# A change to a kernel

A Trainium2 kernel in raw Bass. Each change is traced through the code before it is run; then its result is given, and at the end why.

## The inputs

From the reference program:

~~~python
kernel_name = 'mk_lm_tower_d2_tok_ids768_r4_d96c30'
~~~

The reference program's inputs, by name, type and shape:

~~~text
x: int32 [16, 256]
L0_tok_embedding: float32 [8000, 192]
L0_tok_pos_enc: float32 [256, 192]
L0_tok_ln_g: float32 [4, 192]
L0_tok_ln_b: float32 [4, 192]
L0_tok_Win: float32 [4, 384, 192]
L0_tok_b_in: float32 [4, 384]
L0_tok_convw: float32 [4, 192, 4]
L0_tok_convb: float32 [4, 192]
L0_tok_Wd: float32 [4, 192, 192]
L0_tok_bd: float32 [4, 192]
L0_tok_WB: float32 [4, 192, 192]
L0_tok_bB: float32 [4, 192]
L0_tok_WC: float32 [4, 192, 192]
L0_tok_bC: float32 [4, 192]
L0_tok_Wout: float32 [4, 192, 192]
L0_tok_bout: float32 [4, 192]
L0_attn_Wq: float32 [192, 768]
L0_attn_Wk: float32 [192, 768]
L0_attn_Wv: float32 [192, 384]
L0_attn_Wg: float32 [192, 384]
L0_attn_Wo: float32 [384, 192]
L0_attn_gn_weight: float32 [384]
L0_attn_gn_bias: float32 [384]
L0_ffn_slots: float32 [64, 192]
L0_ffn_scale: float32 [64]
L0_ffn_fc1_weight: float32 [64, 192, 768]
L0_ffn_fc1_bias: float32 [64, 768]
L0_ffn_fc2_weight: float32 [64, 768, 192]
L0_ffn_fc2_bias: float32 [64, 192]
L0_ffn_norm_weight: float32 [192]
L1_attn_qkv_w: float32 [576, 192]
L1_attn_qkv_b: float32 [576]
L1_attn_qkv_B: float32 [576, 192]
L1_attn_proj_w: float32 [192, 192]
L1_attn_proj_b: float32 [192]
L1_attn_proj_B: float32 [192, 192]
L1_ffn_fc1_w: float32 [768, 192]
L1_ffn_fc1_b: float32 [768]
L1_ffn_fc2_w: float32 [192, 768]
L1_ffn_fc2_b: float32 [192]
L1_ffn_gate_pair: float32 [6, 2, 192]
L1_ffn_atom_in_w: float32 [5, 768, 192]
L1_ffn_atom_in_b: float32 [5, 768]
L1_ffn_atom_out_w: float32 [5, 192, 768]
L1_ffn_atom_out_b: float32 [5, 192]
L1_ffn_balance_bias: float32 [6, 2]
~~~

## The kernel

This version passes the check below. Parts that the changes do not touch are left out, as marked.

~~~python
from contextlib import ExitStack
import concourse.bass as bass
import numpy as np
from concourse import mybir
F32 = mybir.dt.float32
I32 = mybir.dt.int32
ALU = mybir.AluOpType
ACT = mybir.ActivationFunctionType
AX_X = mybir.AxisListType.X
P = 128
B, S, D = 16, 256, 192
V = 8000
L = 4
TAPS = 4
HD = D // 2
TILES = B * S // P
GT = 4
NG = TILES // GT
GB = 2
N = GT * P
EPS = 1e-5
NVEC = 26
V_G, V_BT, V_BU, V_BV, V_CW, V_CB, V_BD, V_BB, V_BC = 0, 2, 4, 6, 8, 16, 18, 20, 22
# ... lines 24 to 28 left out
SLOTS, FF = 64, 768
FC = FF // P
RING = 4
H1, HD1 = 12, 16
# ... lines 33 to 35 left out
QT = HD
TH = QT // HD1
QC = H1 // TH
NCLS, NATOMS = 6, 5
CT_N = NCLS * B
def build(nc, A, out, slot_out):
    ctx = ExitStack()
    with ctx:
# ... lines 44 to 47 left out
        banks = ctx.enter_context(nc.psum_tensor("banks", [P, 8, 512], F32))
        X = sb("X", [P, TILES, D])
# ... lines 50 to 53 left out
        ident = sb("ident", [P, P])
# ... lines 55 to 62 left out
        hT = sb("hT", [HD, 2, N])
# ... lines 64 to 130 left out
        b2 = cw(SLOTS, D)
        slT = sb("slT", [HD, 2, SLOTS])
# ... lines 133 to 136 left out
        ca = carve(arena, 0)
        CT = ca(SLOTS, B * S)
        YT = ca(HD, 2, SLOTS, B)
        xw = [ca(P, GT, D) for _ in range(2)]
        tokn = ca(P, GT, D)
# ... lines 142 to 150 left out
        cmx = ca(P, GT)
        Cl = ca(P, GT, SLOTS)
        csum = ca(P, GT)
        crec = ca(P, GT)
        eT = ca(P, GT, SLOTS)
        yv = ca(SLOTS, GB, D)
        ca = carve(arena, B * S + 2 * SLOTS * B)
        y2all = ca(SLOTS, B, D)
        ys = [ca(HD, 2, B) for _ in range(2)]
        hraw = [ca(B, FF) for _ in range(2)]
# ... lines 161 to 168 stand in the diff
        wp1 = aw(HD, 2, D)
        qkb = aw(QT, 2 * QC)
        vb1 = aw(P, D)
        pb1 = aw(P, D)
        assert 2 * 2 * QC * QT + 4 * D + 2 * QC + 2 * D <= 3200
        da = carve(arena, 0)
        qkT = [[da(QT, N) for _ in range(2 * QC)] for _ in range(2)]
        va = [da(P, GT, H1 // 2, 3, HD1) for _ in range(2)]
        pT = [da(P, HG, 2, S) for _ in range(2)]
        probs = [da(P, HG, 2, S) for _ in range(2)]
# ... lines 179 to 231 left out
        s_tr = sem("transposed_in_psum")
        s_hT = sem("hT_evacuated")
# ... lines 234 to 249 left out
        s_qkp = sem("qk_in_psum")
# ... lines 251 to 275 left out
        s_tokn = sem("unit_tokens_ready")
        s_lt = sem("logits_in_psum")
        s_mx = sem("dispatch_max_ready")
        s_nmx = sem("dispatch_max_negated")
        s_E = sem("dispatch_exp_ready")
        s_cmx = sem("combine_max_ready")
        s_sub = sem("combine_shifted")
# ... lines 283 to 306 left out
        s_cp = sem("combine_operands_copied")
        s_y2 = sem("slot_outputs_ready")
        s_co = sem("mixture_out_in_psum")
# ... lines 310 to 313 left out
        s_jp = sem("shared_bank_filled")
        s_je = sem("shared_bank_emptied")
# ... lines 316 to 348 left out
        def wait(eng, s_, v):
            if not isinstance(v, int) or v > 0:
                eng.wait_ge(s_, v)
        def ln_stats(dve, q, t0, mul=1.0, add=EPS):
# ... lines 353 to 359 left out
            dve.tensor_scalar(vare[:, :], mv[:, :, 1], mul, add, ALU.mult, ALU.add).then_inc(s_var, 1)
# ... lines 361 to 363 left out
        def ln_apply(dve, q, t0, free=None):
            dve.wait_ge(s_rstd, q + 1)
            dve.wait_ge(*(free or (s_tr, q * 2)))
# ... lines 367 to 369 left out
        def transpose_group(pe, q, tq=None):
            pe.wait_ge(s_xn, (q + 1) * GT)
            pe.wait_ge(s_hT, (q if tq is None else tq) * 2)
            for k in range(2):
                for i in range(GT):
                    ins = pe.transpose(banks[0:HD, k, i * P:(i + 1) * P], xn[:, i, k * HD:(k + 1) * HD], ident[:, :])
                ins.then_inc(s_tr, 1)
# ... lines 377 to 381 left out
        NT = L * NG
# ... lines 383 to 401 left out
        Q_MIX = NT + NG
        AW = 6 * 16
        Q_ATT = Q_MIX + NG
        JOBS_FIRST = 2 + 2 * QC + GT + 2
# ... lines 406 to 413 left out
        def group_jobs(first, more, more2):
            jobs = {}
            for u in range(UN):
                if more and u % 2 == 0:
                    jobs[u, 0] = ("qk", u // 2)
                if more and u in (1, 5):
                    jobs[u, 0] = ("v", u // 4 * 2)
                    jobs[u, 1] = ("v", u // 4 * 2 + 1)
                if u == 3 and not first:
                    jobs[u, 1] = ("proj", 1)
                if u == 6:
                    jobs[u, 1] = ("proj", 0)
                if more2 and u == UN - 1:
# ... lines 427 to 432 stand in the diff
            body(0, 0, JOBS_FIRST, group_jobs(True, True, True))
            with eng.Fori(0, (NG - 4) // 2) as k:
                body(2 * k + 1, 1, base(2 * k + 1), group_jobs(False, True, True))
                body(2 * k + 2, 0, base(2 * k + 2), group_jobs(False, True, True))
            body(NG - 3, 1, base(NG - 3), group_jobs(False, True, True))
            body(NG - 2, 0, base(NG - 2), group_jobs(False, True, False))
            body(NG - 1, 1, base(NG - 1) - 2, group_jobs(False, False, False))
        JOBS_TAIL = JOBS_FIRST + JOBS * (NG - 1) - 1 - 2 + 2
        def run_mix(body):
            def run(eng):
                body(0, 0, True, False)
                with eng.Fori(0, (NG - 2) // 2) as k:
                    body(2 * k + 1, 1, True, True)
                    body(2 * k + 2, 0, True, True)
                body(NG - 1, 1, True, True)
                body(NG, 0, False, True)
            return run
        def more(i):
            return not isinstance(i, int) or i < NG - 1
        def run_slots(eng, body):
            for r in range(RING):
                body(r, r, 0)
            with eng.Fori(1, SLOTS // RING) as k:
# ... lines 456 to 465 stand in the diff
            for dst, name in ((slots, "slots"), (slot_scale, "slot_scale")):
                sp.dma_start(dst, A[name]).then_inc(s_sw, 16)
            sp.dma_start(vec[:, :, 0:V_NBD], A["vec"]).then_inc(s_vec, 16)
            sp.dma_start(win, A["win"][0]).then_inc(s_win, 16)
            sp.dma_start(pos[:, :, :], A["pos"]).then_inc(s_pos, 16)
            sp.dma_start(boutb, A["bout"].rearrange("(o l) d -> o l d", o=1).broadcast_to((P, L, D))).then_inc(s_vec, 16)
# ... lines 472 to 479 left out
            sp.dma_start(normw, A["normw"].rearrange("(o d) -> o d", o=1).broadcast_to((P, D))).then_inc(s_cw, 16)
# ... lines 481 to 493 left out
            for dst, name in ((vb1, "vb1"), (pb1, "pb1")):
                sp.dma_start(dst, A[name].rearrange("(o d) -> o d", o=1).broadcast_to((P, D))).then_inc(s_aw, 16)
# ... lines 496 to 499 left out
            sp.dma_start(b2f, A["b2f"].rearrange("(o d) -> o d", o=1).broadcast_to((P, D))).then_inc(s_fw, 16)
# ... lines 501 to 512 left out
            sp.dma_start(y2all, slot_out).then_inc(s_y2a, 16)
# ... lines 514 to 517 left out
            sp.wait_ge(s_je, JOBS_TAIL + 1)
# ... lines 519 to 521 left out
            with sp.Fori(0, NG) as g:
                sp.wait_ge(s_eres, 2 * g + 2)
                for t in range(GT):
                    lo = NCLS if t % 2 == 0 else 0
                    sp.dma_start(rows_out[lo:, bass.ds(g * GT + t, 1), :],
                                 X[lo:, bass.ds(g * GT + t, 1), :]).then_inc(s_out, 16)
# ... lines 528 to 532 left out
        def _(pool):
            pool.memset(ident[:, :], 0.0).then_inc(s_const, 1)
# ... lines 535 to 537 left out
            pool.affine_select(out=own_rows[:, :], in_=own_rows[:, :], compare_op=ALU.is_ge, fill=0.0, base=0,
                               pattern=[[-HD1, TH]], channel_multiplier=1).then_inc(s_const, 1)
            pool.wait_ge(s_const, 4)
            pool.affine_select(out=own_rows[:, :], in_=own_rows[:, :], compare_op=ALU.is_ge, fill=0.0, base=HD1 - 1,
                               pattern=[[HD1, TH]], channel_multiplier=-1).then_inc(s_const, 1)
# ... lines 543 to 555 left out
            def step(j, par, on):
                if 2 in on:
                    pool.wait_ge(s_hc, j - 1)
                    wait(pool, s_yp, j - 2)
                    pool.tensor_tensor(hsum, hc[:, 0, :], hc[:, 1, :], ALU.add).then_inc(s_hsum, 1)
                if isinstance(j, int) and j + 4 < NG:
                    gather(j + 4)
                if -2 in on:
# ... lines 564 to 570 left out
                    pool.tensor_tensor(xg, xg, bb, ALU.add).then_inc(s_bout, 1)
            run_tok(pool, step)
            def ret(g, cur, prev):
                if cur:
                    for h in range(H0):
                        for w in range(2):
                            n = 12 * g + 2 * h + w
                            pool.wait_ge(s_rot, 3 * n + 3)
                            pool.tensor_tensor(qk[w][h % 2], qk[w][h % 2], swp[w], ALU.add).then_inc(s_radd, 1)
# ... lines 580 to 595 left out
            def add_bias(g, q0, bias, done):
                pool.wait_ge(s_xn, GT * (q0 + g + 1))
                xg = X[:, bass.ds(g * GT, GT), :]
                pool.tensor_tensor(xg, xg, bias.rearrange("p (o d) -> p o d", o=1).broadcast_to((P, GT, D)),
                                   ALU.add).then_inc(done, 1)
            def separate_keys(U, u, par, keys_out):
                b, c = u // QG, u % QG
                first = c * HG % TH
                pool.wait_ge(s_je, keys_out)
                wait(pool, s_p1, HG * (U - 1))
                k = qkT[par][QC + c * HG // TH][:, b * S:(b + 1) * S]
                pool.tensor_tensor(kd[u % 2], k.rearrange("p (o s) -> p o s", o=1).broadcast_to((QT, HG, S)),
                                   own_rows[:, first:first + HG].rearrange("p (h o) -> p h o", o=1)
                                   .broadcast_to((QT, HG, S)), ALU.mult).then_inc(s_kd, 1)
# ... lines 610 to 643 left out
        def _(dve):
# ... lines 645 to 647 left out
            dve.tensor_tensor(tok_fix[:, :], tok_neg[:, :], tok_i[:, :], ALU.add).then_inc(s_fix, 1)
# ... lines 649 to 663 left out
            def scan_part(j):
# ... lines 665 to 671 left out
                dve.tensor_tensor_scan(hs.rearrange("p k n -> p (k n)"), dec.rearrange("p k n -> p (k n)"),
                                       inp.rearrange("p k n -> p (k n)"), 0.0, ALU.mult, ALU.add).then_inc(s_scan, 1)
# ... lines 674 to 677 left out
            def conv_part(j, par):
# ... lines 679 to 685 left out
                for k in range(2):
                    dve.tensor_scalar(ucv[k], u[:, k, :, 3:3 + S], col(V_CW + 2 * 3 + k), col(V_CB + k),
                                      ALU.mult, ALU.add).then_inc(s_conv, 1)
                for n, tap in enumerate((2, 1, 0)):
                    for k in range(2):
                        dve.wait_ge(s_conv, 8 * j + 2 * n + k + 1)
                        dve.scalar_tensor_tensor(ucv[k], u[:, k, :, tap:tap + S], col(V_CW + 2 * tap + k), ucv[k],
                                                 ALU.mult, ALU.add).then_inc(s_conv, 1)
            def residual_part(j):
# ... lines 695 to 699 left out
                for i in range(GT):
                    xt = X[:, bass.ds(j % NG * GT + i, 1), :].rearrange("p a d -> p (a d)")
                    dve.scalar_tensor_tensor(xt, banks[:, 2 + i // 2, (i % 2) * D:(i % 2 + 1) * D],
                                             ysum[:, i:i + 1], xt,
                                             ALU.mult, ALU.add).then_inc(s_res, 1)
            def step(j, par, on):
# ... lines 706 to 711 left out
                if -2 in on:
                    q = j + 2
                    if isinstance(q, int) and q < NG:
                        dve.wait_ge(s_gath[q], 16 * GT)
                        for b in range(GB):
                            xb = X[:, q * GT + 2 * b:q * GT + 2 * b + 2, :]
                            dve.tensor_tensor(xb, xb, pos[:, :, :], ALU.add).then_inc(s_emb, 1)
                        dve.wait_ge(s_emb, (q + 1) * GB)
# ... lines 720 to 724 left out
            def rotary(g, h, w):
# ... lines 726 to 729 left out
                dve.wait_ge(s_qkp, n + 1)
# ... lines 731 to 750 left out
            def gn_stats(g):
# ... lines 752 to 763 left out
                dve.tensor_tensor(gmv[:, :, 1], gmv[:, :, 1], gmsq, ALU.add).then_inc(s_gn, 1)
            def gn_var(g):
# ... lines 766 to 771 left out
                dve.scalar_tensor_tensor(gvar, gs[:, :, 1], EPS, gmsq, ALU.add, ALU.subtract).then_inc(s_gn, 1)
            def gn_apply(g):
# ... lines 774 to 786 left out
                for c in range(NCH):
                    for b in range(GB):
                        n = 2 * c + b
                        dve.tensor_scalar(ng[:, c, b * S:(b + 1) * S], oT[:, c, b * S:(b + 1) * S], gsc[:, n:n + 1],
                                          gbi[:, n:n + 1], ALU.mult, ALU.add).then_inc(s_gn, 1)
# ... lines 792 to 794 left out
            def ret_residual(g):
                dve.wait_ge(s_rop, g + 1)
                for i in range(2):
                    xt = X[:, bass.ds(g * GT + 2 * i, 2), :]
                    dve.tensor_tensor(xt, banks[:, i, 0:2 * D].rearrange("p (t d) -> p t d", t=2), xt,
                                      ALU.add).then_inc(s_rres, 1)
# ... lines 801 to 825 left out
            def shift_logits(g):
                dve.wait_ge(s_lt, 2 * g + 1)
                dve.reduce_max(mx, banks[0:SLOTS, 2, :].rearrange("p (b t) -> p b t", b=GB), AX_X).then_inc(s_mx, 1)
                dve.wait_ge(s_mx, g + 1)
                wait(dve, s_E, 2 * g)
                dve.tensor_scalar(nmx, mx, -1.0, None, ALU.mult).then_inc(s_nmx, 1)
                dve.wait_ge(s_lt, 2 * g + 2)
# ... lines 833 to 836 left out
                dve.tensor_tensor(Cl, lg, per_tile(cmx, SLOTS), ALU.subtract).then_inc(s_sub, 1)
# ... lines 838 to 841 left out
            def weighted_norm(i, par):
# ... lines 843 to 845 left out
                for t in range(GT):
                    xt = X[:, bass.ds(i * GT + t, 1), :].rearrange("p a d -> p (a d)")
# ... lines 848 to 862 left out
            def unit_tokens(i, par):
                dve.wait_ge(s_rn, i + 1)
                dve.wait_ge(s_tr, 2 * (Q_MIX + i))
                for t in range(GT):
                    dve.tensor_scalar(tokn[:, t, :], xw[par][:, t, :], rn[:, t:t + 1], None, ALU.mult).then_inc(s_tokn, 1)
# ... lines 868 to 895 left out
            def bias_fc1(n, r):
                dve.wait_ge(s_ht, n + 1)
                wait(dve, s_gl, n - 1)
                dve.tensor_tensor(hb[r % 2].rearrange("p (c b) -> p c b", c=FC),
                                  banks[:, 4 + r % 2, 0:FC * B].rearrange("p (c b) -> p c b", c=FC),
                                  b1[:, bass.ds(n, 1), :].rearrange("p o c -> p c o").broadcast_to((P, FC, B)),
                                  ALU.add).then_inc(s_hb, 1)
            def slot(n, r, k):
                if not isinstance(n, int) or n >= 1:
                    bias_fc1(n - 1, (r - 1) % RING)
                dve.wait_ge(s_fc1, n + 1)
                wait(dve, s_ht, n - 1)
                dve.tensor_copy(hraw[r % 2], banks[0:B, 2 * (r % 2):2 * (r % 2) + 2, :].rearrange("p a n -> p (a n)")
# ... lines 909 to 933 stand in the diff
            def norm_apply(g, *free):
                ln_apply(dve, Q_ATT + g, g * GT, free)
            def att_residual(g, b, n):
                job_wait(n)
                dve.wait_ge(s_pb, g + 1)
                xt = X[:, bass.ds(g * GT + 2 * b, 2), :]
                dve.tensor_tensor(xt, banks[:, 6, 0:2 * D].rearrange("p (t d) -> p t d", t=2), xt,
                                  ALU.add).then_inc(s_je, 1)
# ... lines 942 to 945 left out
            def att(g, par, base, jobs):
                for u in range(UN):
# ... lines 948 to 967 left out
                    if u == 2 and (UN - 1, 1) in jobs:
                        norm_stats(g + 2)
                    if u == 4 and (UN - 1, 1) in jobs:
                        norm_apply(g + 2, s_jp, base)
            dve.wait_ge(s_cres, 2 * NG)
            for v in va:
                dve.memset(v[:, :, :, 1, :], 0.0).then_inc(s_da, 1)
            norm_stats(0)
# ... lines 976 to 986 stand in the diff
            def ffn_norm(g):
                ln_stats(dve, Q_FFN + g, g * GT)
                if isinstance(g, int) and g == 0:
                    ln_apply(dve, Q_FFN, 0, (s_jp, JOBS_TAIL))
                else:
                    ln_apply(dve, Q_FFN + g, g * GT, (s_tr, 2 * (Q_ATT + g)))
# ... lines 993 to 1027 left out
            def class_out():
                for a in range(NATOMS):
# ... lines 1030 to 1032 left out
                    for k in range(2):
                        dve.tensor_scalar(classes(cand[1 - role][:, k, :], which),
                                          banks[0:HD, 6 + a % 2, k * w:(k + 1) * w].rearrange("p (n b) -> p n b", b=B),
                                          atom_b2[:, a, k:k + 1], None, ALU.add).then_inc(s_cand, 1)
                for r in range(2):
                    dve.wait_ge(s_candT, 1)
                    wait(dve, s_fin, r)
                    dve.scalar_tensor_tensor(fin[r], banks[0:CT_N, 7, r * D:(r + 1) * D], pick[:, r:r + 1],
                                             fin[0] if r else cls_x, ALU.mult, ALU.add).then_inc(s_fin, 1)
            def ffn(g, par, cur, prev):
                if cur and not (isinstance(g, int) and g == NG - 1):
                    ffn_norm(g + 1)
                if prev:
                    dve.wait_ge(s_f2, g)
                    dve.wait_ge(s_b2f, g)
                    for i in range(2):
                        xt = X[:, bass.ds((g - 1) * GT + 2 * i, 2), :]
                        dve.tensor_tensor(xt, banks[:, 6 + i, 0:2 * D].rearrange("p (t d) -> p t d", t=2), xt,
                                          ALU.add).then_inc(s_eres, 1)
# ... lines 1052 to 1056 left out
            dve.wait_ge(s_je, JOBS_TAIL + 1)
# ... lines 1058 to 1061 left out
        def _(act):
# ... lines 1063 to 1065 left out
            act.activation(slT[:, :, :], banks[0:HD, 0, 0:2 * SLOTS].rearrange("p (k s) -> p k s", k=2),
                           ACT.Identity).then_inc(s_slT, 1)
# ... lines 1068 to 1071 left out
            def step(j, par, on):
                if 0 in on:
                    if not isinstance(j, int) or j >= 2:
                        act.wait_ge(s_conv, 8 * (j - 1))
                    for k in range(2):
                        act.wait_ge(s_uvp, 4 * j + k + 1)
                        act.activation(upad[par][:, k, :, TAPS - 1:],
                                       banks[0:HD, 4 + k, :].rearrange("p (b t) -> p b t", b=GB),
                                       ACT.Identity, bias=col(j // NG, V_BU + k), scale=1.0).then_inc(s_uve, 1)
                    if not isinstance(j, int) or j >= 2:
                        act.wait_ge(s_wop, j - 1)
                    for k in range(2):
                        act.wait_ge(s_uvp, 4 * j + k + 3)
                        act.activation(sv[par][:, k, :], banks[0:HD, 6 + k, :], ACT.Sigmoid,
                                       bias=col(j // NG, V_BV + k), scale=1.0).then_inc(s_uve, 1)
                if -1 in on:
                    q = j + 1
                    act.wait_ge(s_uvp, 4 * q)
                    for k in range(2):
                        act.wait_ge(s_tr, 2 * q + k + 1)
                        act.activation(hT[:, k, :], banks[0:HD, k, :], ACT.Identity,
                                       bias=col(q // NG, V_BT + k), scale=col(q // NG, V_G + k)).then_inc(s_hT, 1)
                if 1 in on:
                    q = j - 1
                    for n, (dst, c, free) in enumerate(((dec, V_NBD, s_scan), (Bs, V_BB, s_inp), (Cs, V_BC, s_hc))):
                        act.wait_ge(free, q)
                        for k in range(2):
                            act.wait_ge(s_zp, 6 * q + 2 * n + k + 1)
                            act.activation(dst[:, k, :], banks[0:HD, 4 + (2 * n + k) % 4, :],
                                           ACT.Sigmoid if n == 0 else ACT.Identity,
                                           bias=col(q // NG, c + k), scale=-1.0 if n == 0 else 1.0).then_inc(s_ze, 1)
            run_tok(act, step)
            def plain_hT(q, free, value):
                act.wait_ge(free, value)
                for k in range(2):
                    act.wait_ge(s_tr, 2 * q + k + 1)
                    act.activation(hT[:, k, :], banks[0:HD, k, :], ACT.Identity).then_inc(s_hT, 1)
            def ret(g, cur, prev):
# ... lines 1110 to 1112 left out
                for i in range(GT):
                    act.wait_ge(s_vgp, 7 * g + i + 1)
                    act.activation(vt[:, i, :], banks[:, 4, 0:HV], ACT.Identity).then_inc(s_vge, 1)
                act.wait_ge(s_ng, g)
                for c in range(NCH):
                    act.wait_ge(s_vgp, 7 * g + GT + c + 1)
                    act.activation(gate[:, c, :], banks[:, 4, :], ACT.Silu).then_inc(s_vge, 1)
                    if c != 1:
                        act.wait_ge(s_pv, H0 * g + (2 if c == 0 else 4))
                        act.activation(oT[:, c // 2, :], banks[:, 5, :], ACT.Identity).then_inc(s_oT, 1)
# ... lines 1123 to 1125 left out
                act.activation(oT[:, 2, :], banks[:, 5, :], ACT.Identity).then_inc(s_oT, 1)
            plain_hT(NT, s_uvp, 4 * NT)
            act.wait_ge(s_res, TOK_DONE)
            run_groups(act, ret)
            def squares(i, par):
                act.wait_ge(s_xw, i + 1)
                wait(act, s_n2c, i)
                wait(act, s_n2, GT * i)
                for t in range(GT):
# ... lines 1135 to 1145 stand in the diff
                    wait(act, s_yv, 2 * g)
                    for b in range(GB):
                        act.activation(E_[:, b * S:(b + 1) * S], banks[0:SLOTS, 2, b * S:(b + 1) * S], ACT.Exp,
# ... lines 1149 to 1167 stand in the diff
            def copy_input(n, r):
                wait(act, s_fc1, n - 1)
                act.activation(ys[r % 2], YT[:, :, bass.ds(n, 1), :].rearrange("p k o b -> p k (o b)"),
                               ACT.Identity).then_inc(s_ys, 1)
            def finish_slot(n, r, k):
# ... lines 1173 to 1178 left out
                act.activation(fo[:, r, :], banks[0:B, 6 + r % 2, 0:D], ACT.Identity).then_inc(s_y2c, 1)
                if r == RING - 1:
                    act.wait_ge(s_y2c, n + 1)
                    act.dma_start(slot_out[bass.ds(RING * k, RING)].rearrange("s b d -> b s d"), fo
                                  ).then_inc(s_y2d, 16)
            def slot(n, r, k):
                copy_input(n, r)
                if not (isinstance(n, int) and n == 0):
                    finish_slot(n - 1, (r - 1) % RING, k if r else k - 1)
# ... lines 1188 to 1206 stand in the diff
                wait(act, s_rd, U - 1)
                for h in range(HG):
                    act.wait_ge(s_neg, HG * U + h + 1)
                    for n in range(2):
                        act.activation(probs[par][:, h, n, :], banks[:, h, n * S:(n + 1) * S], ACT.Exp,
                                       bias=neg_max[:, 2 * h + n:2 * h + n + 1], scale=1.0,
                                       accum_out=den1[par][:, 2 * h + n:2 * h + n + 1]).then_inc(s_ex, 1)
            def keep_output(n_b, used):
                act.wait_ge(s_av, QG * (n_b + 1))
                act.wait_ge(s_jp, used)
                act.activation(aoT, banks[0:HD, 7, :].rearrange("p (k n) -> p k n", k=2), ACT.Identity).then_inc(s_ao, 1)
            def att(g, par, base, jobs):
                for u in range(UN):
                    exps(UN * g + u, u % 2)
                    for k in range(2):
                        if (u, k) in jobs:
                            kind, item, n = jobs[u, k]
                            if kind == "qk":
                                qk_out(1 - par, item, base + n)
                            elif kind == "hT":
                                half_hT(item, base + n)
                    if u == 1 and not (isinstance(g, int) and g == 0):
                        keep_output(GB * g - 1, base)
                    if u == 5:
                        keep_output(GB * g, base + (jobs[3, 1][2] + 1 if (3, 1) in jobs else 0))
            act.wait_ge(s_cres, 2 * NG)
            act.wait_ge(s_qb, 1)
# ... lines 1234 to 1240 stand in the diff
            keep_output(GB * NG - 1, JOBS_TAIL)
            def ffn(g, par, cur, prev):
                if cur:
                    wait(act, s_f2, g - 1)
                    for c in range(FC):
                        act.wait_ge(s_f1, FC * g + c + 1)
                        act.activation(hid[par][:, c, :], banks[:, 2 + (FC * par + c) % 4, :], ACT.Gelu,
                                       bias=b1f[:, c:c + 1], scale=1.0).then_inc(s_gf, 1)
                    if not (isinstance(g, int) and g == NG - 1):
                        plain_hT(Q_ATT + g + 1, s_f1, FC * (g + 1))
                if isinstance(g, int) and g == 0:
# ... lines 1252 to 1257 left out
                    act.activation(cls_T, banks[0:HD, 6, 0:2 * CT_N].rearrange("p (k n) -> p k n", k=2),
                                   ACT.Identity).then_inc(s_clTe, 1)
                    for a in range(NATOMS):
# ... lines 1261 to 1263 left out
                        for c in range(FC):
                            act.activation(classes(cls_h[role][:, c, :], which),
                                           banks[:, 7 - a % 2, c * w:(c + 1) * w].rearrange("p (n b) -> p n b", b=B),
                                           ACT.Gelu, bias=atom_b1[:, a, c:c + 1], scale=1.0).then_inc(s_ag, 1)
                    act.wait_ge(s_cls, CLS_NORMS + 5)
                    act.activation(prob, lg1, ACT.Exp).then_inc(s_cexp2, 1)
            act.wait_ge(s_je, JOBS_TAIL + 1)
# ... lines 1271 to 1274 left out
        def _(pe):
# ... lines 1276 to 1282 left out
            def two_halves(o, w, x):
                pe.matmul(o, w(0), x(0), start=True, stop=False)
                return pe.matmul(o, w(1), x(1), start=False, stop=True)
# ... lines 1286 to 1293 left out
            def y_part(j, transposed):
                pe.wait_ge(s_hsum, j + 1)
                if transposed:
                    pe.wait_ge(s_hT, 2 * (j + 4))
# ... lines 1298 to 1300 left out
            def uv_part(j):
                pe.wait_ge(s_win, (j // NG + 1) * 16)
                pe.wait_ge(s_hT, 2 * j + 2)
                for c in range(4):
                    if not isinstance(j, int) or j >= 2:
                        pe.wait_ge(s_ze, 6 * (j - 2) + (5, 6, 3, 4)[c])
                    two_halves(banks[0:HD, 4 + c, :], lambda k: win[:, k, c * HD:(c + 1) * HD],
                               lambda k: hT[:, k, :]).then_inc(s_uvp, 1)
# ... lines 1309 to 1338 left out
            def vg(g, n):
# ... lines 1340 to 1343 left out
                else:
                    c = n - GT
                    two_halves(banks[:, 4, :], lambda k: wg[:, k, c * P:(c + 1) * P],
                               lambda k: hT[:, k, :]).then_inc(s_vgp, 1)
            def qk_item(g, h, w):
# ... lines 1349 to 1351 left out
                two_halves(banks[:, 2 + w, :], lambda k: (wq, wk)[w][:, k, h * P:(h + 1) * P],
                           lambda k: hT[:, k, :]).then_inc(s_qkp, 1)
# ... lines 1354 to 1377 left out
            def gn_sums(g):
                pe.wait_ge(s_gn, GN_STEPS * g + 14)
                pe.wait_ge(s_hT, 2 * (NT + g + 1) if not isinstance(g, int) or g < NG - 1 else 2 * (NT + NG))
# ... lines 1381 to 1389 left out
            def ret(g, cur, prev):
                if cur:
                    pe.wait_ge(s_hT, 2 * (NT + g) + 2)
# ... lines 1393 to 1408 left out
                if cur:
                    pv(g, H0 - 2)
                    scores(g, H0 - 1)
                    if not (isinstance(g, int) and g == NG - 1):
                        pe.wait_ge(s_rres, 2 * g)
                        transpose_group(pe, NT + g + 1)
                    pv(g, H0 - 1)
            pe.wait_ge(s_rw, RET_W)
            pe.wait_ge(s_ysum, NT)
            transpose_group(pe, NT)
# ... lines 1419 to 1432 stand in the diff
                    for t in range(GT):
# ... lines 1434 to 1449 stand in the diff
                        ins = flip(pe, banks[0:SLOTS, 5, t * P:(t + 1) * P], Cl[:, t, :], ident[:, :], t == 0)
                    ins.then_inc(s_trc, 1)
                    pe.wait_ge(s_eT, g + 1)
                    wait(pe, s_yv, 2 * g)
                    for b in range(GB):
# ... lines 1455 to 1460 stand in the diff
                        for k in range(2):
                            c = (2 * b + k) * SLOTS
                            ins = flip(pe, banks[0:HD, 7, c:c + SLOTS], yv[:, b, k * HD:(k + 1) * HD],
                                       ident[0:SLOTS, 0:SLOTS], b + k == 0)
                    ins.then_inc(s_trY, 1)
# ... lines 1466 to 1490 left out
            def slot(n, r, k):
                if isinstance(n, int) and n == 0:
# ... lines 1493 to 1495 left out
                transpose_hidden(n - 1, before)
                fc1(n, r, k)
                fc2(n - 1, before, k if r else k - 1)
            pe.wait_ge(s_YT, GB * NG)
# ... lines 1500 to 1530 stand in the diff
                pe.wait_ge(s_ao, n_b + 1)
                for t in range(2):
                    ins = two_halves(banks[:, 6, t * D:(t + 1) * D], lambda k: aoT[:, k, t * P:(t + 1) * P],
                                     lambda k: wp1[:, k, :])
                ins.then_inc(s_jp, 1)
            def scores(U, u, par):
                b, c = u // QG, u % QG
                q, k = qkT[par][c * HG // TH], kd[u % 2]
# ... lines 1539 to 1555 left out
            def values_out(U, u, par):
                b, c = u // QG, u % QG
                pe.wait_ge(s_pe, U + 1)
                if c == 0:
                    wait(pe, s_ao, U // QG if isinstance(U, int) else (U - u) // QG + b)
# ... lines 1561 to 1581 left out
            def att(g, par, base, jobs):
                for u in range(UN):
# ... lines 1584 to 1589 left out
                    if u >= 2 or not isinstance(g, int) or g:
                        values_out(U - 2, (u - 2) % UN, par if u >= 2 else 1 - par)
                    if (u, 1) in jobs:
                        run_job(g, base, jobs[u, 1])
            pe.wait_ge(s_aw, AW)
            pe.wait_ge(s_cres, 2 * NG)
# ... lines 1596 to 1604 stand in the diff
            last = UN * NG
            transpose_probs(last - 1, 1)
            values_out(last - 2, UN - 2, 1)
            values_out(last - 1, UN - 1, 1)
            project(GB * NG - 1, JOBS_TAIL)
            def ffn(g, par, cur, prev):
                if cur:
                    pe.wait_ge(s_hT, 2 * (Q_ATT + g) + 2)
                    for c in range(FC):
                        wait(pe, s_gf, FC * g + c - 3)
                        two_halves(banks[:, 2 + (FC * par + c) % 4, :], lambda k: w1f[:, k, c * P:(c + 1) * P],
                                   lambda k: hT[:, k, :]).then_inc(s_f1, 1)
# ... lines 1617 to 1671 left out
            pe.wait_ge(s_je, JOBS_TAIL + 1)
# ... lines 1673 to 1703 left out
def kernel(**a):
# ... lines 1705 to 1732 left out
    data.update(wqk=halves(np.concatenate([wq, wk])), wv1=halves(wv), wp1=halves(m["proj_w"]),
                qkb=np.concatenate([bq, bk]).reshape(2 * QC, QT).T, vb1=bv, pb1=m["proj_b"])
# ... lines 1735 to 1750 left out
~~~

## The check

Each version is built for the chip and then run in the instruction-level simulator with its race detector on. The run must end, and the outputs must be finite and agree with the reference within bounds. A version can fail by a data race, a semaphore race, a deadlock, NaN or inf, wrong values, a read of memory that it has not written, or a refusal by the build. The simulator fills memory that was never written with NaN and refuses most reads of bytes that still belong to an earlier tile. The race detector takes semaphore waits and drains, with what follows from them, as order. Queue order serves between TensorE's matmuls and transposes, except in the row-tile case below; on another engine it does not order a compute instruction's write after an earlier compute instruction's read, whatever the distance. It also counts as data races, when nothing orders them, two engines on one PSUM bank and 32-partition quadrant, reads included; two matmuls from different row tiles of one tiling mode into one bank and quadrant; and two Pool instructions in which different Q7 cores both read or both write the same 16 partitions, the cores being counted from each operand's start partition. A wait on an engine's compute instruction covers its earlier compute instructions. Most reads of SBUF or PSUM bytes last written under another tensor's name are refused, padding included.

## Change 1, to the kernel above

~~~diff
--- before.py
+++ after.py
@@ -161,8 +161,8 @@
         fo = ca(B, RING, D)
         hb = [ca(P, FC * B) for _ in range(2)]
         gl = [ca(P, FC * B) for _ in range(2)]
-        CTs = ca(SLOTS, N)
-        y2 = ca(SLOTS, GB, D)
+        CTs = [ca(SLOTS, N) for _ in range(2)]
+        y2 = [ca(SLOTS, GB, D) for _ in range(2)]
         aw = carve(w_arena, 0)
         wqk = aw(HD, 2, 2 * QC * QT)
         wv1 = aw(HD, 2, D)
@@ -427,6 +427,8 @@
                     jobs[u, 0] = ("hT", 0)
                     jobs[u, 1] = ("hT", 1)
             return {k: (*v, n) for n, (k, v) in enumerate(jobs.items())}
+        def turn(n):
+            return 6 + n % 2
         def run_attention(eng, body):
             def base(g):
                 return JOBS_FIRST + JOBS * g - 1
@@ -456,10 +458,12 @@
                 for r in range(RING):
                     body(RING * k + r, r, k)
         def run_combine(eng, body):
-            body(0, True, False)
-            with eng.Fori(1, NG) as g:
-                body(g, True, True)
-            body(NG, False, True)
+            body(0, 0, True, False)
+            body(1, 1, True, True)
+            with eng.Fori(1, NG // 2) as k:
+                body(2 * k, 0, True, True)
+                body(2 * k + 1, 1, True, True)
+            body(NG, 0, False, True)
         @block.sync
         def _(sp):
             sp.dma_start(tok_i[:, :], A["tok_idx"]).then_inc(s_idx, 16)
@@ -909,25 +913,26 @@
                                 [:, 0:FF]).then_inc(s_hr, 1)
             run_slots(dve, slot)
             bias_fc1(SLOTS - 1, RING - 1)
-            def combine(g, cur, prev):
+            def combine(g, par, cur, prev):
+                if cur:
+                    wait(dve, s_co, g - 1)
+                    dve.tensor_tensor(y2[par], y2all[:, bass.ds(g * GB, GB), :],
+                                      b2.rearrange("p (o d) -> p o d", o=1).broadcast_to((SLOTS, GB, D)),
+                                      ALU.add).then_inc(s_y2, 1)
                 if prev:
                     dve.wait_ge(s_co, g)
                     for i in range(2):
                         xt = X[:, bass.ds((g - 1) * GT + 2 * i, 2), :]
-                        dve.tensor_tensor(xt, banks[:, i, 0:2 * D].rearrange("p (t d) -> p t d", t=2), xt,
+                        dve.tensor_tensor(xt, banks[:, 2 * (1 - par) + i, 0:2 * D].rearrange("p (t d) -> p t d", t=2), xt,
                                           ALU.add).then_inc(s_cres, 1)
-                if cur:
-                    wait(dve, s_co, g)
-                    dve.tensor_tensor(y2, y2all[:, bass.ds(g * GB, GB), :],
-                                      b2.rearrange("p (o d) -> p o d", o=1).broadcast_to((SLOTS, GB, D)),
-                                      ALU.add).then_inc(s_y2, 1)
             dve.wait_ge(s_y2a, 16)
             run_combine(dve, combine)
             def job_wait(n):
                 dve.wait_ge(s_jp, n + 1)
-            def values(par, t, n):
+            def values(par, t, n, bank=6):
                 job_wait(n)
-                dve.tensor_tensor(va[par][:, t, :, ::2, :], banks[:, 6, 0:D].rearrange("p (a h d) -> p a h d", h=2, d=HD1),
+                dve.tensor_tensor(va[par][:, t, :, ::2, :],
+                                  banks[:, bank, 0:D].rearrange("p (a h d) -> p a h d", h=2, d=HD1),
                                   vb1.rearrange("p (a h d) -> p a h d", h=2, d=HD1), ALU.add).then_inc(s_je, 1)
             def norm_stats(g):
                 ln_stats(dve, Q_ATT + g, g * GT)
@@ -976,11 +981,11 @@
             norm_apply(0, s_tr, 2 * Q_ATT)
             dve.wait_ge(s_aw, AW)
             dve.tensor_scalar(qkb[:, 0:QC], qkb[:, 0:QC], HD1 ** -0.5, None, ALU.mult).then_inc(s_qb, 1)
+            norm_stats(1)
+            norm_apply(1, s_jp, 2)
             dve.wait_ge(s_da, 2)
             for t in range(GT):
-                values(0, t, 2 + 2 * QC + t)
-            norm_stats(1)
-            norm_apply(1, s_jp, 2)
+                values(0, t, 2 + 2 * QC + t, turn(2 + 2 * QC + t))
             run_attention(dve, att)
             keep_transposed(UN * NG - 1, 1)
             att_residual(NG - 1, 1, JOBS_TAIL)
@@ -1135,11 +1140,6 @@
                     act.activation(sq[:, t, :], xw[par][:, t, :], ACT.Square, accum_out=n2[:, t:t + 1]).then_inc(s_n2, 1)
             def mix(i, par, cur, prev):
                 g = i - 1
-                if cur:
-                    if isinstance(i, int) and i == 0:
-                        plain_hT(Q_MIX, s_qkp, 12 * NG)
-                    else:
-                        plain_hT(Q_MIX + i, s_lt, 2 * i)
                 if prev:
                     act.wait_ge(s_nmx, g + 1)
                     wait(act, s_tre, g)
@@ -1149,19 +1149,26 @@
                                        bias=nmx[:, b:b + 1], scale=1.0, accum_out=den[:, b:b + 1]).then_inc(s_E, 1)
                     act.wait_ge(s_sub, g + 1)
                     act.activation(Cl, Cl, ACT.Exp).then_inc(s_cexp, 1)
+                if prev:
                     act.wait_ge(s_tre, g + 1)
                     wait(act, s_y, g)
                     act.activation(eT, banks[:, 4, 0:GT * SLOTS].rearrange("p (t s) -> p t s", t=GT),
                                    ACT.Identity).then_inc(s_eT, 1)
                     act.wait_ge(s_trc, g + 1)
                     act.activation(CT[:, bass.ds(g * N, N)], banks[0:SLOTS, 5, :], ACT.Identity).then_inc(s_CT, 1)
+                if cur:
+                    if isinstance(i, int) and i == 0:
+                        plain_hT(Q_MIX, s_qkp, 12 * NG)
+                    else:
+                        plain_hT(Q_MIX + i, s_lt, 2 * i)
+                if more(i):
+                    squares(i + 1, 1 - par)
+                if prev:
                     act.wait_ge(s_trY, g + 1)
                     for b in range(GB):
                         act.activation(YT[:, :, :, bass.ds(g * GB + b, 1)].rearrange("p k s o -> p k (s o)"),
                                        banks[0:HD, 7, b * 2 * SLOTS:(b + 1) * 2 * SLOTS]
                                        .rearrange("p (k s) -> p k s", k=2), ACT.Identity).then_inc(s_YT, 1)
-                if more(i):
-                    squares(i + 1, 1 - par)
             act.wait_ge(s_rres, 2 * NG)
             squares(0, 0)
             run_mix(mix)(act)
@@ -1188,19 +1195,19 @@
             act.wait_ge(s_YT, GB * NG)
             run_slots(act, slot)
             finish_slot(SLOTS - 1, RING - 1, SLOTS // RING - 1)
-            def combine(g, cur, prev):
+            def combine(g, par, cur, prev):
                 if cur:
-                    wait(act, s_co, g)
-                    act.activation(CTs, CT[:, bass.ds(g * N, N)], ACT.Identity).then_inc(s_cp, 1)
+                    wait(act, s_co, g - 1)
+                    act.activation(CTs[par], CT[:, bass.ds(g * N, N)], ACT.Identity).then_inc(s_cp, 1)
             run_combine(act, combine)
             def half_hT(k, n):
                 act.wait_ge(s_jp, n + 1)
                 act.activation(hT[:, k, :], banks[0:HD, 6, :], ACT.Identity).then_inc(s_je, 1)
-            def qk_out(par, i, n):
+            def qk_out(par, i, n, bank=6):
                 w, c = i % 2, i // 2
                 act.wait_ge(s_jp, n + 1)
                 m = w * QC + c
-                act.activation(qkT[par][m], banks[0:QT, 6, :], ACT.Identity, bias=qkb[:, m:m + 1],
+                act.activation(qkT[par][m], banks[0:QT, bank, :], ACT.Identity, bias=qkb[:, m:m + 1],
                                scale=1.0 if w else HD1 ** -0.5).then_inc(s_je, 1)
             def exps(U, par):
                 wait(act, s_pt, U - 1)
@@ -1234,7 +1241,7 @@
             for k in range(2):
                 half_hT(k, k)
             for i in range(2 * QC):
-                qk_out(0, i, 2 + i)
+                qk_out(0, i, 2 + i, turn(2 + i))
             for k in range(2):
                 half_hT(k, JOBS_FIRST - 2 + k)
             run_attention(act, att)
@@ -1419,14 +1426,6 @@
             run_groups(pe, ret)
             def mix(i, par, cur, prev):
                 g = i - 1
-                if cur:
-                    pe.wait_ge(s_tokn, GT * (i + 1))
-                    pe.wait_ge(s_hT, 2 * (Q_MIX + i))
-                    for k in range(2):
-                        for t in range(GT):
-                            ins = pe.transpose(banks[0:HD, k, t * P:(t + 1) * P], tokn[:, t, k * HD:(k + 1) * HD],
-                                               ident[:, :])
-                        ins.then_inc(s_tr, 1)
                 if prev:
                     pe.wait_ge(s_E, 2 * g + 2)
                     wait(pe, s_eT, g)
@@ -1434,16 +1433,6 @@
                         ins = flip(pe, banks[:, 4, t * SLOTS:(t + 1) * SLOTS], E_[:, t * P:(t + 1) * P],
                                    ident[0:SLOTS, 0:SLOTS], t == 0)
                     ins.then_inc(s_tre, 1)
-                if cur:
-                    pe.wait_ge(s_hT, 2 * (Q_MIX + i) + 2)
-                    wait(pe, s_E, 2 * i)
-                    two_halves(banks[0:SLOTS, 2, :], lambda k: slT[:, k, :], lambda k: hT[:, k, :]).then_inc(s_lt, 1)
-                    wait(pe, s_sub, i)
-                    for t in range(GT):
-                        ins = two_halves(banks[:, 3, t * SLOTS:(t + 1) * SLOTS],
-                                         lambda k: hT[:, k, t * P:(t + 1) * P], lambda k: slT[:, k, :])
-                    ins.then_inc(s_lt, 1)
-                if prev:
                     pe.wait_ge(s_cn, g + 1)
                     wait(pe, s_CT, g)
                     for t in range(GT):
@@ -1455,6 +1444,23 @@
                         ins = two_halves(banks[0:SLOTS, 6, b * D:(b + 1) * D], lambda k: eT[:, 2 * b + k, :],
                                          lambda k: xw[1 - par][:, 2 * b + k, :])
                     ins.then_inc(s_y, 1)
+                if cur:
+                    pe.wait_ge(s_tokn, GT * (i + 1))
+                    pe.wait_ge(s_hT, 2 * (Q_MIX + i))
+                    for k in range(2):
+                        for t in range(GT):
+                            ins = pe.transpose(banks[0:HD, k, t * P:(t + 1) * P], tokn[:, t, k * HD:(k + 1) * HD],
+                                               ident[:, :])
+                        ins.then_inc(s_tr, 1)
+                    pe.wait_ge(s_hT, 2 * (Q_MIX + i) + 2)
+                    wait(pe, s_E, 2 * i)
+                    two_halves(banks[0:SLOTS, 2, :], lambda k: slT[:, k, :], lambda k: hT[:, k, :]).then_inc(s_lt, 1)
+                    wait(pe, s_sub, i)
+                    for t in range(GT):
+                        ins = two_halves(banks[:, 3, t * SLOTS:(t + 1) * SLOTS],
+                                         lambda k: hT[:, k, t * P:(t + 1) * P], lambda k: slT[:, k, :])
+                    ins.then_inc(s_lt, 1)
+                if prev:
                     pe.wait_ge(s_yv, 2 * g + 2)
                     wait(pe, s_YT, 2 * g)
                     for b in range(GB):
@@ -1500,31 +1506,32 @@
             run_slots(pe, slot)
             transpose_hidden(SLOTS - 1, RING - 1)
             fc2(SLOTS - 1, RING - 1, SLOTS // RING - 1)
-            def combine(g, cur, prev):
-                if prev:
-                    pe.wait_ge(s_y2, g)
-                    pe.wait_ge(s_cp, g)
+            def combine(g, par, cur, prev):
+                if cur:
+                    pe.wait_ge(s_y2, g + 1)
+                    pe.wait_ge(s_cp, g + 1)
                     wait(pe, s_cres, 2 * (g - 1))
                     for t in range(GT):
-                        ins = pe.matmul(banks[:, t // 2, (t % 2) * D:(t % 2 + 1) * D], CTs[:, t * P:(t + 1) * P],
-                                        y2[:, t // 2, :], start=True, stop=True)
+                        ins = pe.matmul(banks[:, 2 * par + t // 2, (t % 2) * D:(t % 2 + 1) * D],
+                                        CTs[par][:, t * P:(t + 1) * P], y2[par][:, t // 2, :], start=True, stop=True)
                     ins.then_inc(s_co, 1)
             run_combine(pe, combine)
             def task(n):
-                wait(pe, s_je, n)
+                lax = isinstance(n, int) and 2 < n < JOBS_FIRST - 2 and n != 2 + 2 * QC
+                wait(pe, s_je, n - lax)
             def half_transpose(q, k, n):
                 task(n)
                 pe.wait_ge(s_xn, GT * (q + 1))
                 for t in range(GT):
                     ins = pe.transpose(banks[0:HD, 6, t * P:(t + 1) * P], xn[:, t, k * HD:(k + 1) * HD], ident[:, :])
                 ins.then_inc(s_jp, 1)
-            def qk_in(i, n):
+            def qk_in(i, n, bank=6):
                 task(n)
                 m = ((i % 2) * QC + i // 2) * QT
-                two_halves(banks[0:QT, 6, :], lambda k: wqk[:, k, m:m + QT], lambda k: hT[:, k, :]).then_inc(s_jp, 1)
-            def v_in(t, n):
+                two_halves(banks[0:QT, bank, :], lambda k: wqk[:, k, m:m + QT], lambda k: hT[:, k, :]).then_inc(s_jp, 1)
+            def v_in(t, n, bank=6):
                 task(n)
-                two_halves(banks[:, 6, 0:D], lambda k: hT[:, k, t * P:(t + 1) * P],
+                two_halves(banks[:, bank, 0:D], lambda k: hT[:, k, t * P:(t + 1) * P],
                            lambda k: wv1[:, k, :]).then_inc(s_jp, 1)
             def project(n_b, n):
                 task(n)
@@ -1596,9 +1603,9 @@
             for k in range(2):
                 half_transpose(Q_ATT, k, k)
             for i in range(2 * QC):
-                qk_in(i, 2 + i)
+                qk_in(i, 2 + i, turn(2 + i))
             for t in range(GT):
-                v_in(t, 2 + 2 * QC + t)
+                v_in(t, 2 + 2 * QC + t, turn(2 + 2 * QC + t))
             for k in range(2):
                 half_transpose(Q_ATT + 1, k, JOBS_FIRST - 2 + k)
             run_attention(pe, att)
~~~

### Trace

1. The diff, hunk by hunk.
 - Arena: `CTs` and `y2` become pairs.
 - `turn(n)` gives bank 6 or 7.
 - `run_combine` passes a parity and unrolls by two.
 - DVE `combine`: `y2[par]` first, residual from banks `2*(1-par)+i`; waits on `s_co`.
 - DVE `values`: a bank argument.
 - DVE prologue: `norm_stats(1)`/`norm_apply(1, s_jp, 2)` move ahead of the four `values`.
 - ACT `mix`: `plain_hT` moves behind the eT and CT copies, the YT copies go last.
 - ACT `combine` and `qk_out`: parity and bank.
 - PE `mix`: token transposes and logits move behind the slot-input matmul (`s_y`).
 - PE `combine`: issues group g in body g, banks `2*par + t//2`.
 - PE `task`: `lax` lowers some `s_je` waits by one; `qk_in`, `v_in` take a bank.

2. Space. The second carve starts at 4096+2048 = 6144 floats: y2all to 9216, ys to 9280, hraw to 10816, fo to 11584, hb to 11776, gl to 11968, CTs to 12992, y2 to 13760. It ended at 12864, so growth is 3584 bytes. The arena's size is on a left-out line, so the total against it cannot be formed.

3. Combine trips. Bodies: (0,0), (1,1), Fori k=1..3 gives 2..7, then (8,0,False,True). Every group 0..7 is issued once. In body 8, `2*(1-0)` = 2 reads banks 2 and 3, and group 7 (parity 1) wrote banks 2 and 3. In body 1, parity 1 reads banks 0 and 1, written by group 0. Indices agree.

4. Can PE overwrite a bank pair still being read? PE g waits `wait(pe, s_cres, 2 * (g - 1))`. Group 2 (banks 0,1) waits 2, which is both residuals of group 0; group 7 waits 12, groups 0..5. The previous owner is always g-2. DVE reading banks 0,1 while PE writes 2,3 is no collision; the Trainium skill's PSUM page names only the same bank and quadrant. Closed.

5. Are `CTs[par]` and `y2[par]` free when rewritten? Both writers wait `s_co >= g-1`, which means groups 0..g-2 finished, the last reader of that parity included. For g=0 and 1 no wait is made and each half is fresh. PE reads after `s_y2 >= g+1` and `s_cp >= g+1`, so the bytes are written first.

6. Does the cycle of waits close? DVE body g: y2(g) on `s_co` g-1, then residual g-1 on `s_co` g. PE g needs y2(g), the copy of g, and residuals up to g-2, which DVE did in body g-1. At g=1: y2(1) with no wait, PE 1 needs `s_cres` 0. At g=7: y2(7) after `s_co` 6. No cycle.

7. First use of banks 2,3 by group 1 and of 0,1 by group 0. The slot phase has DVE copying hidden rows out of banks 0..3. Those copies precede `y2` on DVE's queue, and PE waits `s_y2`; a wait on an engine's compute instruction covers its earlier compute instructions. Ordered.

8. Prologue jobs. QC = 2, so jobs 0,1 are transposes, 2..5 qk, 6..9 v, 10,11 transposes; JOBS_FIRST = 12. `lax` holds for n = 3,4,5,7,8,9. Waits on `s_je`: job 2: 2; 3: 2; 4: 3; 5: 4; 6: 6; 7: 6; 8: 7; 9: 8; 10: 10; 11: 11. Banks: 6,7,6,7 for 2..5 and 6,7,6,7 for 6..9. Job 4 needs job 2 emptied (value 3), job 5 job 3 (4), job 7 job 5 (6), job 8 job 6 (7), job 9 job 7 (8). All match.

9. Can two engines' `s_je` increments stand in for each other? ACT makes 1..6. DVE's first `values` waits `s_jp >= 7`, and PE does job 6 only at `s_je` 6, so DVE makes 7..10 strictly after. Then job 10 waits 10 and ACT makes 11 and 12. Each value has one maker; this is what excluding n = 6 secures.

10. Bank 7 at job 3: the earlier reader is ACT `finish_slot(63, 3)` (`6 + r % 2` = 7). It precedes ACT's combine copies, which PE waited for through `s_cp`. Bank 7 is next used by `values_out` in the attention loop, behind job 10's wait for `s_je` 10, so job 9 is emptied. In loops `n` is symbolic: `lax` is False and `n - False` changes nothing.

11. `norm_apply(1, s_jp, 2)` moved earlier. It overwrites `xn` after both group-0 half transposes finished, which `s_jp` 2 says. Job 2 onward does not need `values`, and `s_qb` still comes first, so ACT's `qk_out` is released. Does `norm_stats(1)` now meet `norm_apply(0)` on shared statistics without the `s_jp` waits of `values` between? The guards inside `ln_stats` (353 to 359) and the rstd producer are left out. The printed `ffn_norm(g + 1)` in FFN body 0 is a further stats call with no printed residual wait ahead of it in that body, which points to internal guards but does not prove them.

12. The mixture, middle body i=3, g=2. PE: transposes of E(2) after `s_E` 6; Cl(2) after `s_cn` 3; y(2) after `s_eT` 3 and `s_yv` 4. ACT: E(2), Cl exp, eT(2) after tre, CT(2) after trc. Neither waits on group 3's tokens. Then PE transposes tokens 3, ACT `plain_hT` waits `s_lt` 6 (logits 0..2), PE logits wait `s_E` 6 and `s_sub` 3. Then `s_yv` 6, trY, YT.

13. Does DVE still fit? Its body order is left out. The old ACT order put `plain_hT(i)`, fed by `unit_tokens(i)`, before E(g) and Cl exp, so DVE had to issue `unit_tokens(i)` before anything waiting on Cl exp. `unit_tokens(i)` waits `s_tr` `2*(Q_MIX+i)`, met in body i-1. So tokens, then `s_cn`, then yv on `s_y` all proceed in the new order.

14. `squares(i+1)` now ahead of the YT copies: it needs `s_xw` i+2. The buffer `xw[1-par]` was last read by y(g), already issued by PE before the tokens of i; yv(g) needs `s_y` and the earlier trY. No printed line makes `xw` wait on `s_YT`. ACT then reaches YT(g), while PE's trY waits only for `s_yv`. No cycle appears.

15. PSUM in the new order: bank 4 by `s_eT` g, 5 by `s_CT` g, 6 by `s_yv` 2g, 7 by `s_YT` 2g, 2 by `s_E` 2i, 3 by `s_sub` i, 0 and 1 by `s_hT`. Every guard moved with its block. Body 8 runs only the prev parts; body 0 only cur parts and `squares(1)`.

16. Later overlap of the new arena bytes: attention writers run after `s_cres` 16 directly, or on Pool through `s_je`, so combine's reads of `CTs[1]` and `y2[1]` are past.

17. Weighing: no printed line shows a fault. The remaining doubt is the unseen arena size, the DVE mix body and the inside of `ln_stats`. The riskiest new access is the two-bank prologue under `lax`, closed by `wait(pe, s_je, n - lax)` with n = 6 and n = 10 held strict. A pass is expected.

Verdict before the run: it passes the check (chance of passing: 83 in 100).

### Result

The version passed the check.

## Why change 1 passed

A near version failed with a semaphore race:

~~~text
SemaphoreRace: Pool (I-738) waits for semaphore $212 shared_bank_emptied >= 6, which can be met by Activation (I-6017) (incremented it to 2), Activation (I-6019) (incremented it to 3), Activation (I-6021) (incremented it to 4), Activation (I-6023) (incremented it to 5), Activation (I-6025) (incremented it to 6) and also by Activation (I-6017) (incremented it to 2), Activation (I-6019) (incremented it to 3), Activation (I-6021) (incremented it to 4), Activation (I-6023) (incremented it to 5), DVE (I-3356) (incremented it to 7): on hardware the wait may pass after either.
~~~

From that version to this one:

~~~diff
--- before.py
+++ after.py
@@ -1518,5 +1518,5 @@
             run_combine(pe, combine)
             def task(n):
-                lax = isinstance(n, int) and 2 < n < JOBS_FIRST - 2 and n != 2 + 2 * QC + 1
+                lax = isinstance(n, int) and 2 < n < JOBS_FIRST - 2 and n != 2 + 2 * QC
                 wait(pe, s_je, n - lax)
             def half_transpose(q, k, n):
~~~

The place most likely to break is `task`, which lets PE run one job ahead by lowering its wait on `s_je`. ACT makes the first six increments (jobs 0 to 5) and DVE makes 7 to 10 (jobs 6 to 9). With QC = 2, `n != 2 + 2 * QC` keeps job 6 strict: PE fills its bank only at `s_je` 6, and DVE's `values` needs `s_jp` 7. DVE's first increment therefore follows all six of ACT's.

The near version excluded `2 + 2 * QC + 1` = 7, so job 6 waited only for 5. DVE's I-3356 could then increment before ACT's I-6025. The message says exactly this of Pool's I-738: its wait for 6 could be met by I-6025, or by I-3356 in its place. That wait is likely `pool.wait_ge(s_je, keys_out)` in `separate_keys`, ahead of the read of `qkT`; released by DVE, it would not cover job 5's output.

Job 7, lax here, still waits for 6, which is job 5 having emptied bank 7.

The deciding rule comes from the check and the message: different increments must not be able to meet one wait. Before the change, `wait(pe, s_je, n)` gave that order at every job.

The trace in hindsight. The forecast was right. Step 9 decided it: each `s_je` value has one maker, and "this is what excluding n = 6 secures". The near version's message confirms that reason. Step 8's recounted waits hold: 2, 2, 3, 4, 6, 6, 7, 8, 10, 11 for jobs 2 to 11.

Two sentences say too much, without changing the verdict. Step 11's "Job 2 onward does not need `values`" holds only for jobs 2 to 7: jobs 8, 9 and 10 wait for `s_je` 7, 8 and 10, which `values` makes. The move is safe because `norm_apply(1, s_jp, 2)` needs only jobs 0 and 1. Step 14's "PE's trY waits only for `s_yv`" leaves out the printed `wait(pe, s_YT, 2 * g)`, which step 15 lists and which the previous body's YT copies meet.

Step 2 left the arena's limit open, step 11 the guards inside `ln_stats`, and step 13 DVE's mixture order, all on left-out lines. Step 11 partly leaned on a guess from `ffn_norm`. The pass settles these for the build and the simulator; a chip run is not run.

To carry over. When a shared counter's wait is lowered to let a producer run one job ahead, find the job where the incrementing engine changes and keep its wait strict, or another wait on that counter may be met by the wrong engine.
